# A change to a kernel

A Trainium2 kernel in Tile. Each change is traced through the code before it is run; then its result is given, and at the end why.

## The inputs

From the reference program:

~~~python
kernel_name = 'mk_conv_attn_hybrid_d2_conv_nchw256_1e4387'
~~~

The reference program's inputs, by name, type and shape:

~~~text
x: float32 [4, 256, 64, 64]
L0_conv_w_off: float32 [27, 256, 3, 3]
L0_conv_b_off: float32 [27]
L0_conv_w_conv: float32 [256, 256, 3, 3]
L1_attn_gamma: float32 [256]
L1_attn_beta: float32 [256]
L1_attn_Wq: float32 [256, 256]
L1_attn_Wk: float32 [256, 256]
L1_attn_Wv: float32 [256, 256]
L1_attn_Wg: float32 [256, 256]
L1_attn_bg: float32 [256]
L1_attn_Wo: float32 [256, 256]
L1_attn_bo: float32 [256]
L1_ffn_router_w: float32 [8, 256]
L1_ffn_w1: float32 [8, 256, 256]
L1_ffn_b1: float32 [8, 256]
L1_ffn_w2: float32 [8, 256, 256]
L1_ffn_b2: float32 [8, 256]
~~~

## The kernel

This version passes the check below. Parts that the changes do not touch are left out, as marked.

~~~python
import math
from contextlib import ExitStack
import concourse.bass as bass
import concourse.tile as tile
from concourse import mybir
from concourse.masks import make_identity
from concourse._compat import with_exitstack
F32 = mybir.dt.float32
I32 = mybir.dt.int32
AF = mybir.ActivationFunctionType
ALU = mybir.AluOpType
AX = mybir.AxisListType
PSUM = bass.MemoryType.PSUM
DRAM = bass.MemoryType.DRAM
P = 128
B, C, H, W = 4, 256, 64, 64
HW = H * W
NCH = C // P
K2 = 9
NR = HW // P
NOFF = 3 * K2
QUAD = 32
TH, TW = H + 3, W + 2
HEADS, DHEAD = 8, 32
NE = 8
BLK = 512
NT = BLK // P
RB = BLK // W
STEPS = NR * K2
NGB = 10
AHEAD = NGB + 1
LOAD_AHEAD = 6
FIRST = 32
PERIOD = 22
NBLK = HW // BLK
GROUP = 8
EPS = 1e-5
TOK = B * HW
CAP = TOK + BLK
NTILE = (2 * TOK + NE * (BLK - 1)) // BLK
NG = B * NT
ROW = C + 4
ATT_SCALE = 1.0 / math.sqrt(DHEAD) / math.sqrt(HW)
# ... lines 44 to 66 left out
):
    nc = tc.nc
    V, S, T, G = nc.vector, nc.scalar, nc.tensor, nc.gpsimd
    const = ctx.enter_context(tc.tile_pool(name="const", bufs=1))
    dram = ctx.enter_context(tc.tile_pool(name="dram", bufs=1, space=DRAM))
    ident = const.tile([P, P], F32, name="ident")
    make_identity(nc, ident)
    nhalf = const.tile([P, 4], F32, name="nhalf")
    G.memset(nhalf, -0.5)
    def block_diagonal(pool, name, size, value):
        m = pool.tile([P, P], F32, name=name)
# ... lines 78 to 88 left out
    def per_channel(ap, name):
        t = const.tile([P, NCH], F32, name=name)
        with nc.allow_non_contiguous_dma(reason="a small vector, one element per partition"):
            nc.sync.dma_start(t, ap.rearrange("(ch p) -> p ch", p=P))
        return t
    gamma_c = per_channel(gamma, "gamma_c")
    beta_c = per_channel(beta, "beta_c")
    bg_c = per_channel(bg, "bg_c")
    def load_weight(pool, ap, name):
        t = pool.tile([P, NCH, ap.shape[1]], F32, name=name)
        nc.sync.dma_start(t, ap.rearrange("(ch p) o -> p ch o", p=P))
        return t
    issued = []
    def in_turn(ins, others):
        for other in others:
            tc.add_manual_dep(
                ins.ins, other.ins.name,
                mybir.DependencyInfo(mybir.DependencyClass.NoSync, mybir.DependencyReason.DATA),
                reason="order of issue",
            )
    def rstd_of(pool, var, n, name, twice=False):
        ve = pool.tile([P, n], F32, name=f"{name}_ve", tag=f"ve{n}")
        if twice:
            V.tensor_scalar(ve, var, 1.0 + EPS, EPS * EPS, ALU.mult, ALU.add)
        else:
            V.tensor_scalar(ve, var, EPS, None, ALU.add)
        r = pool.tile([P, n], F32, name=f"{name}_rstd", tag=f"rstd{n}")
        issued.append(G.tensor_tensor(r, ve, nhalf[:, :n], ALU.pow))
        return r
    def layernorm(pool, dst, src, name, twice=False):
        st = pool.tile([P, NT, V.BN_STATS_DIM], F32, name=f"{name}_st", tag="ln_st")
        mv = pool.tile([P, NT, V.BN_AGGR_DIM], F32, name=f"{name}_mv", tag="ln_mv")
        for i in range(NT):
            V.bn_stats(st[:, i, :], src[:, i, :])
            V.bn_aggr(mv[:, i, :], st[:, i, :])
        r = rstd_of(pool, mv[:, :, 1], NT, name, twice)
        for i in range(NT):
            V.tensor_scalar(
                dst[:, i, :], src[:, i, :], mv[:, i, 0:1], r[:, i : i + 1],
                ALU.subtract, ALU.mult,
            )
    tables = [dram.tile([TH * TW, 2 * C], F32, name=f"table{b}") for b in range(B)]
    t1 = [
        [dram.tile([P, NT, C], F32, name=f"t1_{b}_{j}") for j in range(NBLK)]
        for b in range(B)
    ]
    with ExitStack() as actx:
        aw = actx.enter_context(tc.tile_pool(name="a_w", bufs=1))
        ax = actx.enter_context(tc.tile_pool(name="a_x", bufs=2))
        apad = actx.enter_context(tc.tile_pool(name="a_pad", bufs=2))
        ap_ = actx.enter_context(tc.tile_pool(name="a_params", bufs=2))
        atmp = actx.enter_context(tc.tile_pool(name="a_tmp", bufs=1))
        ag = actx.enter_context(tc.tile_pool(name="a_gather", bufs=1))
        asm = actx.enter_context(tc.tile_pool(name="a_sm", bufs=5))
        ast = actx.enter_context(tc.tile_pool(name="a_stage", bufs=2))
        ps_tp = actx.enter_context(tc.tile_pool(name="ps_tp", bufs=4, space=PSUM))
        ps_om = actx.enter_context(tc.tile_pool(name="ps_om", bufs=2, space=PSUM))
        ps_acc = actx.enter_context(tc.tile_pool(name="ps_acc", bufs=2, space=PSUM))
        group_mean = block_diagonal(aw, "group_mean", GROUP, 1.0 / GROUP)
        xraw = {}
        def load_image(b):
            t = ax.tile([P, NCH, HW], F32, name=f"xraw{b}", tag="xraw")
            for ch in range(NCH):
                for h in range(2):
                    cols = slice(h * HW // 2, (h + 1) * HW // 2)
                    nc.sync.dma_start(
                        t[:, ch, cols],
                        x[b, ch * P : (ch + 1) * P].rearrange("p h w -> p (h w)")[:, cols],
                    )
            xraw[b] = t
        load_image(0)
        woff_sb = aw.tile([P, NCH, 3, 3, QUAD], F32, name="woff_sb")
        V.memset(woff_sb, 0.0)
        for ch in range(NCH):
# ... lines 163 to 166 left out
        boff_sb = aw.tile([3 * QUAD, 1], F32, name="boff_sb")
        V.memset(boff_sb, 0.0)
        nc.sync.dma_start(boff_sb[QUAD : QUAD + NOFF], b_off.unsqueeze(1))
        tap_sum = aw.tile([3 * QUAD, NOFF], F32, name="tap_sum")
        for kj in range(3):
            ps = slice(kj * QUAD, (kj + 1) * QUAD)
            V.tensor_copy(tap_sum[ps], ident[ps, kj * QUAD : kj * QUAD + NOFF])
        ocs = [aw.tile([3 * QUAD, RB, W], F32, name=f"oc{n}") for n in range(2)]
        for oc in ocs:
            V.memset(oc, 0.0)
        wconv_sb = aw.tile([P, NCH, K2, C], F32, name="wconv_sb")
        nc.sync.dma_start(wconv_sb, w_conv.rearrange("(ch p) k o -> p ch k o", p=P))
        def entries(b):
            return tables[b].rearrange("(x y) (two c) -> y x two c", y=TH, two=2)
        zeros = aw.tile([P, 4 * C], F32, name="zeros")
        G.memset(zeros, 0.0)
        for b in range(B):
# ... lines 184 to 190 left out
        grid = aw.tile([P, 2, NR, K2], F32, name="grid")
        taps = aw.tile([P, 2, NR, K2], F32, name="taps")
        gi = atmp.tile([P, 2, NR, K2], I32, name="gi", tag="ki32")
# ... lines 194 to 198 left out
        ti = atmp.tile([P, 2, NR, K2], I32, name="ti", tag="ki32")
# ... lines 200 to 202 left out
        params = {}
        def pieces(b):
            out_ = []
            xr = xraw[b]
            st = asm.tile([P, NCH, NBLK, V.BN_STATS_DIM], F32, name=f"gst{b}", tag="gst", bufs=1)
            mv = asm.tile([P, NCH, V.BN_AGGR_DIM], F32, name=f"gmv{b}", tag="gmv", bufs=2)
            gm = asm.tile([P, NCH], F32, name=f"gm{b}", tag="gm", bufs=2)
            dv = asm.tile([P, NCH], F32, name=f"dv{b}", tag="dv", bufs=2)
            nb = asm.tile([P, NCH], F32, name=f"nb{b}", tag="nb", bufs=2)
            ve = asm.tile([P, NCH], F32, name=f"ve{b}", tag="gve", bufs=2)
            rs = asm.tile([P, NCH], F32, name=f"rs{b}", tag="grs", bufs=2)
            pm = []
            def stats(ch, j):
                V.bn_stats(st[:, ch, j, :], xr[:, ch, j * BLK : (j + 1) * BLK])
                if j == NBLK - 1:
                    V.bn_aggr(mv[:, ch, :], st[:, ch].rearrange("p j s -> p (j s)"))
            def group_of(src):
                pm.append(ps_om.tile([P, NCH], F32, name=f"pm{b}_{len(pm)}", tag="om"))
                T.matmul(pm[-1], group_mean, src, start=True, stop=True)
            def deviations():
                V.tensor_copy(gm, pm[0])
                V.tensor_tensor(dv, mv[:, :, 0], gm, ALU.subtract)
                V.tensor_tensor(dv, dv, dv, ALU.mult)
                V.tensor_tensor(dv, dv, mv[:, :, 1], ALU.add)
            def shift():
                V.scalar_tensor_tensor(nb, gm, -1.0, rs, ALU.mult, ALU.mult)
            n = FIRST
            for ch in range(NCH):
                for j in range(NBLK):
                    out_.append((n, lambda ch=ch, j=j: stats(ch, j)))
                    n += 1
# ... lines 234 to 244 left out
            om = atmp.tile([P, NR, NOFF], F32, name=f"om{b}", tag="om")
            def block(q):
                y0 = q * RB - 1
                lo, hi = max(y0, 0), min(y0 + RB + 2, H)
                t = {}
                def norm(ch):
                    if ch == 0:
                        t["xs"] = apad.tile(
                            [P, NCH, RB + 2, W], F32, name=f"xs{b}_{q}", tag="xs"
                        )
                        if lo > y0:
                            G.memset(t["xs"][:, :, 0, :], 0.0)
                        if hi < y0 + RB + 2:
                            G.memset(t["xs"][:, :, RB + 1, :], 0.0)
                    S.activation(
                        t["xs"][:, ch, lo - y0 : hi - y0], xrv[:, ch, lo:hi], AF.Identity,
                        bias=nb[:, ch : ch + 1], scale=rs[:, ch : ch + 1],
                    )
                def turn(i):
                    xc = t["xs"][:, :, 1 : RB + 1].rearrange("p ch y x -> p ch (y x)")
                    t["tp"] = ps_tp.tile([P, C], F32, name=f"tpx{b}_{q}_{i}", tag="tp")
                    for ch in range(NCH):
                        T.transpose(
                            t["tp"][:, ch * P : (ch + 1) * P], xc[:, ch, i::NT],
                            ident,
                        )
                def leave(i):
                    if i == 0:
                        t["zt"] = ast.tile([P, NT, C], F32, name=f"zt{b}_{q}", tag="zt")
                    zt = t["zt"]
                    S.copy(zt[:, i, :], t["tp"])
                    if i < NT - 1:
                        return
                    yy, quads = slice(q * RB + 1, (q + 1) * RB + 1), zt
                    nc.sync.dma_start(tv[yy, 0:W:NT, 1, :], quads[:, 0])
                    for i_ in range(NT - 1):
                        nc.sync.dma_start(
                            tv[yy, i_ + 1 : i_ + W - 2 : NT], quads[:, i_ : i_ + 2]
                        )
                    nc.sync.dma_start(tv[yy, NT : W + 1 : NT, 0, :], quads[:, NT - 1])
                def rows_of(n):
                    if n == 0:
                        t["po"] = ps_om.tile([3 * QUAD, RB, W], F32, name=f"po{b}_{q}", tag="om")
                    ch, ki = divmod(n, 3)
                    T.matmul(
                        t["po"], woff_sb[:, ch, ki].rearrange("p kj o -> p (kj o)"),
                        t["xs"][:, ch, ki : ki + RB],
                        start=(n == 0), stop=(n == NCH * 3 - 1),
                    )
                oc = ocs[q % 2]
                def shifted(kj):
                    ps = slice(kj * QUAD, (kj + 1) * QUAD)
                    to = slice(max(0, 1 - kj), W - max(0, kj - 1))
                    of = slice(max(0, kj - 1), W - max(0, 1 - kj))
                    S.activation(
                        oc[ps, :, to], t["po"][ps, :, of], AF.Identity, bias=boff_sb[ps]
                    )
                def summed(half):
                    if half == 0:
                        t["pt"] = ps_om.tile([P, NT, NOFF], F32, name=f"pt{b}_{q}", tag="om")
                    ocf = oc.rearrange("p y x -> p (y x)")
                    for i in range(half * 2, half * 2 + 2):
                        T.matmul(
                            t["pt"][:, i, :], ocf[:, i * P : (i + 1) * P], tap_sum,
                            start=True, stop=True,
                        )
                def kept():
                    V.tensor_copy(om[:, q * NT : (q + 1) * NT, :], t["pt"])
                at = n + q * PERIOD
                out_.append((at, lambda: norm(0)))
                out_.append((at + 1, lambda: norm(1)))
                for i in range(NT):
                    out_.append((at + 3 + 4 * i, lambda i=i: turn(i)))
                    out_.append((at + 4 + 4 * i, lambda i=i: leave(i)))
                for m in range(NCH * 3):
                    out_.append((at + 4 + 2 * m + m // 2, lambda m=m: rows_of(m)))
                for kj in range(3):
                    out_.append((at + 18 + kj, lambda kj=kj: shifted(kj)))
                out_.append((at + 22, lambda: summed(0)))
                out_.append((at + 23, lambda: summed(1)))
                out_.append((at + 24, kept))
            for q in range(NBLK):
                block(q)
            n += (NBLK - 1) * PERIOD + 25
            shape = [P, 2, NR, K2]
            t = {}
            def tmp(key, tag, dtype=F32, shape=shape):
                t[key] = atmp.tile(shape, dtype, name=f"{key}{b}", tag=tag)
                return t[key]
            def masked():
                S.activation(
                    tmp("mask", "mask", shape=[P, NR, K2]), om[:, :, 2 * K2 :], AF.Sigmoid
                )
            def placed():
                V.tensor_tensor(
                    tmp("pos", "pos"),
                    om[:, :, : 2 * K2].rearrange("p r (k two) -> p two r k", two=2),
                    grid, ALU.add,
                )
            def indexed():
                p0 = t["p0"]
                params[b] = [ap_.tile([P, NR, K2], I32, name=f"idx{b}", tag="idx")]
                V.tensor_scalar(
                    p0[:, 1], p0[:, 1], float(TH), float(TH + 1), ALU.mult, ALU.add
                )
                V.tensor_tensor(params[b][0], p0[:, 0], p0[:, 1], ALU.add)
            def weighted(corner):
                if corner == 0:
                    params[b].append(
                        ap_.tile([P, 4, NR, K2], F32, name=f"wts{b}", tag="wts")
                    )
                wy, wx = (("hi", "lo")[corner // 2], ("hi", "lo")[corner % 2])
                V.tensor_tensor(params[b][1][:, corner], t[wy][:, 0], t[wx][:, 1], ALU.mult)
            def both(key):
                V.tensor_tensor(t[key][:, 0], t[key][:, 0], t["mask"], ALU.mult)
            for fn in (
                placed,
                lambda: V.tensor_tensor(t["pos"], t["pos"], taps, ALU.add),
                lambda: V.tensor_scalar(t["pos"], t["pos"], -1.0, float(H), ALU.max, ALU.min),
                lambda: V.tensor_copy(tmp("pi", "ki32", I32), t["pos"]),
                lambda: V.tensor_copy(tmp("p0", "p0"), t["pi"]),
                lambda: V.tensor_tensor(tmp("over", "over"), t["p0"], t["pos"], ALU.is_gt),
                lambda: V.tensor_tensor(t["p0"], t["p0"], t["over"], ALU.subtract),
                lambda: V.tensor_tensor(tmp("lo", "over"), t["pos"], t["p0"], ALU.subtract),
                lambda: V.tensor_scalar(
                    tmp("hi", "pos"), t["lo"], -1.0, 1.0, ALU.mult, ALU.add
                ),
                indexed,
                lambda: both("hi"),
                lambda: both("lo"),
                *(lambda c=c: weighted(c) for c in range(4)),
            ):
                out_.append((n, fn))
                n += 1
            out_.append((n - 15, masked))
            assert n <= STEPS - AHEAD, n
            return out_
        def emit(todo):
            for _, fn in sorted(todo, key=lambda p: p[0]):
                fn()
        gs = [ag.tile([P, 4 * C], F32, name=f"g{i}") for i in range(NGB)]
        ss, tps, sTs, accs, outs, last_corner = {}, {}, {}, {}, {}, {}
        def split(n):
            b, m = divmod(n, STEPS)
            return b, *divmod(m, K2)
        def gather(n):
            b, r, k = split(n)
            g = G.indirect_dma_start(
                out=gs[n % NGB], out_offset=None, in_=tables[b],
                in_offset=bass.IndirectOffsetOnAxis(
                    ap=params[b][0][:, r, k : k + 1], axis=0
                ),
            )
            buffer = f"buffer {n % NGB}"
            tc.declare_no_dep(g.ins, group=buffer, reason="ordered by the last corner")
            tc.add_to_no_dep_group(buffer, g.ins)
            return g
        def corner0(n):
            b, r, k = split(n)
            ss[n] = asm.tile([P, C], F32, name=f"s{n}", tag="s")
            first = S.activation(
                ss[n], gs[n % NGB][:, :C], AF.Copy, scale=params[b][1][:, 0, r, k : k + 1]
            )
            tc.add_to_no_dep_group(f"buffer {n % NGB}", first.ins)
        def corner(n, c):
            if 0 <= n < B * STEPS:
                b, r, k = split(n)
                last_corner[n] = V.scalar_tensor_tensor(
                    ss[n], gs[n % NGB][:, c * C : (c + 1) * C],
                    params[b][1][:, c, r, k : k + 1], ss[n], ALU.mult, ALU.add,
                )
        def corners(n):
            corner(n, 1)
            corner(n - 1, 3)
            corner(n, 2)
        def turned(n):
            s = ss.pop(n)
            tps[n] = ps_tp.tile([P, C], F32, name=f"tps{n}", tag="tp")
            for ch in range(NCH):
                T.transpose(
                    tps[n][:, ch * P : (ch + 1) * P], s[:, ch * P : (ch + 1) * P], ident
                )
        def to_sbuf(n):
            sTs[n] = asm.tile([P, C], F32, name=f"sT{n}", tag="sT")
            S.copy(sTs[n], tps.pop(n))
        def product(n):
            b, r, k = split(n)
            if k == 0:
                accs[n // K2] = ps_acc.tile([P, C], F32, name=f"acc{b}_{r}", tag="acc")
# ... lines 434 to 445 left out
        def done(tile_):
            b, r = divmod(tile_, NR)
            if r % NT == 0:
                outs[b] = ast.tile([P, NT, C], F32, name=f"o{b}_{r}", tag="o")
            S.copy(outs[b][:, r % NT, :], accs.pop(tile_))
            if r % NT == NT - 1:
                nc.sync.dma_start(t1[b][r // NT], outs[b])
        emit(pieces(0))
        order = {nc.vector.engine, nc.scalar.engine, nc.tensor.engine, nc.gpsimd.engine}
        with tc.manual_schedule(engines=order):
# ... lines 456 to 462 left out
            todo = {}
            for n in range(total + 2):
                b, at = divmod(n + LOAD_AHEAD, STEPS)
                if at == 0 or n == 0:
                    if b + 1 < B:
                        load_image(b + 1)
                        for when, fn in pieces(b + 1):
                            todo.setdefault(b * STEPS + when, []).append(fn)
                if n + 3 < total:
                    corner0(n + 3)
# ... lines 473 to 483 left out
                if n % 2 == 0 and n + NGB < total:
                    g = gather(n + NGB)
                    tc.add_manual_dep(
# ... lines 487 to 493 left out
    state_pool = ctx.enter_context(tc.tile_pool(name="state", bufs=1))
    state = [
        [state_pool.tile([P, BLK * C // P], F32, name=f"st{b}_{j}") for j in range(NBLK)]
        for b in range(B)
    ]
    def channel_major(b, j):
        return state[b][j].rearrange("p (ch n) -> p ch n", ch=NCH)
    def token_major(b, j):
        return state[b][j].rearrange("p (t c) -> p t c", c=C)
    def transpose_in(psum_pool, src, name):
        for ch in range(NCH):
            tp = psum_pool.tile([P, BLK], F32, name=f"{name}_{ch}", tag="tp")
            for i in range(NT):
                T.transpose(
                    tp[:, i * P : (i + 1) * P], src[:, i, ch * P : (ch + 1) * P], ident
                )
            yield ch, tp
    att_pool = ctx.enter_context(tc.tile_pool(name="att", bufs=1))
    att = att_pool.tile([P, NCH, B, B], F32, name="att")
    def project(psum_pool, w, src, ch, name):
        ps = psum_pool.tile([P, BLK], F32, name=name, tag="mm")
        for ci in range(NCH):
            T.matmul(
                ps, w[:, ci, ch * P : (ch + 1) * P], src[:, ci, :],
                start=(ci == 0), stop=(ci == NCH - 1),
            )
        return ps
    with ExitStack() as bctx:
        bw = bctx.enter_context(tc.tile_pool(name="b_w", bufs=1))
        bt = bctx.enter_context(tc.tile_pool(name="b_t", bufs=3))
        bs = bctx.enter_context(tc.tile_pool(name="b_s", bufs=2))
        bqk = bctx.enter_context(tc.tile_pool(name="b_qk", bufs=2 * B + 3))
        ps_tp = bctx.enter_context(tc.tile_pool(name="ps_tpb", bufs=3, space=PSUM))
        ps_mm = bctx.enter_context(tc.tile_pool(name="ps_mmb", bufs=4, space=PSUM))
# ... lines 528 to 530 left out
        parts = bw.tile([P, NCH, B * B, NBLK], F32, name="parts")
        for j in range(NBLK):
            qs, ks = [], []
            for b in range(B):
                t = bt.tile([P, NT, C], F32, name=f"bt{b}_{j}", tag="t")
# ... lines 536 to 543 left out
                q = bqk.tile([P, NCH, BLK], F32, name=f"q{b}_{j}", tag="qk")
                k = bqk.tile([P, NCH, BLK], F32, name=f"k{b}_{j}", tag="qk")
# ... lines 546 to 550 left out
            for s_ in range(B):
                for t_ in range(B):
                    for ch in range(NCH):
                        junk = bs.tile([P, BLK], F32, name=f"junk{s_}{t_}{ch}_{j}", tag="junk")
# ... lines 555 to 559 left out
        per_ch = bw.tile([P, NCH, B * B], F32, name="per_ch")
        V.tensor_reduce(per_ch, parts, AX.X, ALU.add)
        pl = ps_mm.tile([P, NCH * B * B], F32, name="pl", tag="mm")
        T.matmul(pl, head_sum, per_ch.rearrange("p ch n -> p (ch n)"), start=True, stop=True)
        rows = NCH * B
        lg = bw.tile([P, rows, B], F32, name="lg")
        V.tensor_scalar(lg, pl.rearrange("p (r t) -> p r t", t=B), ATT_SCALE, None, ALU.mult)
        mx = bw.tile([P, rows], F32, name="mx")
# ... lines 568 to 578 left out
    xs_rows = dram.tile([NE * CAP + BLK, ROW], F32, name="xs_rows")
    ys_rows = dram.tile([2 * TOK, C], F32, name="ys_rows")
    route_pool = ctx.enter_context(tc.tile_pool(name="route", bufs=1))
    gates = route_pool.tile([P, NBLK, 2, NG], F32, name="gates")
    rank_i = route_pool.tile([P, NE], I32, name="rank_i")
    G.iota(rank_i, pattern=[[-1, NE]], base=NE, channel_multiplier=0)
    rank = route_pool.tile([P, NE], F32, name="rank")
    V.tensor_copy(rank, rank_i)
    base0_i = route_pool.tile([P, NE], I32, name="base0_i")
    G.iota(base0_i, pattern=[[CAP, NE]], base=0, channel_multiplier=0)
    base0 = route_pool.tile([P, NE], F32, name="base0")
    V.tensor_copy(base0, base0_i)
    ones = route_pool.tile([P, P], F32, name="ones")
    G.memset(ones, 1.0)
    earlier = route_pool.tile([P, P], F32, name="earlier")
# ... lines 594 to 598 left out
    not_earlier = route_pool.tile([P, P], F32, name="not_earlier")
    V.tensor_tensor(not_earlier, earlier, ones, ALU.subtract)
    same_expert = route_pool.tile([P, NE, NG], F32, name="same_expert")
    G.memset(same_expert, 1.0)
    G.memset(same_expert[:, :, 0:1], 0.0)
    place_i = route_pool.tile([P, NT], I32, name="place_i")
    G.iota(place_i, pattern=[[1, NT]], base=0, channel_multiplier=NT)
    place = route_pool.tile([P, NT, ROW - C], F32, name="place")
    G.memset(place, 0.0)
    V.tensor_copy(place[:, :, 0], place_i)
    def over_experts(ap):
        return ap.unsqueeze(2).to_broadcast([P, NG, NE])
    def over_tiles(ap):
        return ap.unsqueeze(1).to_broadcast([P, NG, NE])
    def first_max(pool, lg, name, which):
        m = pool.tile([P, NG], F32, name=f"m{which}_{name}", tag=f"top_m{which}")
        V.tensor_reduce(m, lg, AX.X, ALU.max)
        oh = pool.tile([P, NG, NE], F32, name=f"oh{which}_{name}", tag=f"top_oh{which}", bufs=1)
        V.tensor_tensor(oh, lg, over_experts(m), ALU.is_equal)
        V.tensor_tensor(oh, oh, over_tiles(rank), ALU.mult)
        mr = pool.tile([P, NG], F32, name=f"mr{which}_{name}", tag=f"top_mr{which}")
        V.tensor_reduce(mr, oh, AX.X, ALU.max)
        V.tensor_tensor(oh, oh, over_experts(mr), ALU.is_equal)
        return m, oh, mr
    with ExitStack() as bctx:
        bw = bctx.enter_context(tc.tile_pool(name="d_w", bufs=1))
        bt = bctx.enter_context(tc.tile_pool(name="d_t", bufs=2))
        bu = bctx.enter_context(tc.tile_pool(name="d_u", bufs=B + 2))
        bs = bctx.enter_context(tc.tile_pool(name="d_s", bufs=2))
        ps_mm = bctx.enter_context(tc.tile_pool(name="ps_mmd", bufs=4, space=PSUM))
        ps_tp = bctx.enter_context(tc.tile_pool(name="ps_tpd", bufs=2, space=PSUM))
        ps_s = bctx.enter_context(tc.tile_pool(name="ps_sd", bufs=1, space=PSUM))
# ... lines 631 to 634 left out
        bo_sb = bw.tile([P, C], F32, name="bo_sb")
# ... lines 636 to 638 left out
        def value(j, t_):
            if t_ == 0:
                for s_ in range(B):
                    os_[j, s_] = bt.tile(
# ... lines 643 to 652 left out
        def gate(j, b):
            g = gs[j, b] = bt.tile([P, NCH, BLK], F32, name=f"gate{b}_{j}", tag="g")
            for ch in range(NCH):
                S.activation(
                    g[:, ch, :],
                    project(ps_mm, wg_sb, channel_major(b, j), ch, f"pg{b}_{j}_{ch}"),
                    AF.Sigmoid, bias=bg_c[:, ch : ch + 1],
                )
        def residual(j, b):
            for i in range(0, NT, 2):
                t = ts[j, b, i] = bt.tile(
                    [P, 2, C], F32, name=f"dt{b}_{j}_{i}", tag="t", bufs=4
                )
                nc.sync.dma_start(t, t1[b][j][:, i : i + 2])
                V.tensor_tensor(t, t, bo_sb.unsqueeze(1).to_broadcast([P, 2, C]), ALU.add)
        def gated(j, b):
            o, g = os_[j, b], gs.pop((j, b))
            for ch in range(NCH):
                V.tensor_tensor(o[:, ch, :], o[:, ch, :], g[:, ch, :], ALU.mult)
        def output(j, b):
            o = os_.pop((j, b))
            for i in range(0, NT, 2):
                po = ps_mm.tile([P, 2, C], F32, name=f"po{b}_{j}_{i}", tag="mm")
                pos_[j, b, i] = po
                for n in range(2):
                    for ch in range(NCH):
                        T.matmul(
                            po[:, n, :], o[:, ch, (i + n) * P : (i + n + 1) * P],
                            wo_sb[:, ch, :], start=(ch == 0), stop=(ch == NCH - 1),
                        )
        def added(j, b):
            t2 = token_major(b, j)
            for i in range(0, NT, 2):
                V.tensor_tensor(
                    t2[:, i : i + 2, :], pos_.pop((j, b, i)), ts.pop((j, b, i)), ALU.add
                )
        def stats(j, b):
            t2 = token_major(b, j)
            st = bs.tile([P, NT, V.BN_STATS_DIM], F32, name=f"l3st{b}_{j}", tag="ln_st")
            mv = bs.tile([P, NT, V.BN_AGGR_DIM], F32, name=f"l3mv{b}_{j}", tag="ln_mv")
            for i in range(NT):
                V.bn_stats(st[:, i, :], t2[:, i, :])
                V.bn_aggr(mv[:, i, :], st[:, i, :])
            r = rstd_of(bs, mv[:, :, 1], NT, f"l3_{b}_{j}")
            in_turn(issued[-1], scattered)
            scattered.clear()
            lns[j, b] = r, mv
        def shift(j, b):
            r, mv = lns[j, b]
            nb = bs.tile([P, NT], F32, name=f"l3nb{b}_{j}", tag="ln_nb")
            V.scalar_tensor_tensor(nb, mv[:, :, 0], -1.0, r, ALU.mult, ALU.mult)
            lns[j, b] = r, nb
            u = us[j, b] = bu.tile([P, NT, ROW], F32, name=f"u{b}_{j}", tag="u")
            V.tensor_scalar(
                u[:, :, C:], place, float((b * NBLK + j) * BLK), None, ALU.add
            )
        def normed(j, b):
            t2, u = token_major(b, j), us[j, b]
            r, nb = lns.pop((j, b))
            for i in range(NT):
                S.activation(
                    u[:, i, :C], t2[:, i, :], AF.Identity,
                    bias=nb[:, i : i + 1], scale=r[:, i : i + 1],
                )
        def turned(j, b):
            uT = uTs[j, b] = bt.tile([P, NCH, BLK], F32, name=f"uT{b}_{j}", tag="uT", bufs=1)
            for ch, tp in transpose_in(ps_tp, us[j, b], f"tpu{b}_{j}"):
                S.copy(uT[:, ch, :], tp)
        def logits(j, b):
            uT = uTs.pop((j, b))
            pr = ps_s.tile([NE, BLK], F32, name=f"pr{b}_{j}", tag="small")
            for ch in range(NCH):
                T.matmul(
                    pr, rw_sb[:, ch, :], uT[:, ch, :], start=(ch == 0), stop=(ch == NCH - 1),
                )
            lTs[j, b] = bs.tile([NE, BLK], F32, name=f"lT{b}_{j}", tag="lT", bufs=1)
            S.copy(lTs[j, b], pr)
        def logits_back(j, b):
            lT = lTs.pop((j, b))
            if b == 0:
                pls[j] = ps_s.tile([P, NG, NE], F32, name=f"pl{j}", tag="pl")
            for i in range(NT):
                T.transpose(
                    pls[j][:, b * NT + i, :], lT[:, i * P : (i + 1) * P], ident[:NE, :NE]
                )
        picked = {}
        def pick(j):
            lg = bs.tile([P, NG, NE], F32, name=f"lg{j}", tag="lg", bufs=1)
# ... lines 741 to 744 left out
            dl = bs.tile([P, NG], F32, name=f"dl{j}", tag="dl")
# ... lines 746 to 750 left out
            c = bs.tile([P, NE, NG], F32, name=f"c{j}", tag="c", bufs=1)
            V.tensor_tensor(c.rearrange("p e n -> p n e"), oh1, oh2, ALU.add)
            upto = bs.tile([P, NE, NG], F32, name=f"upto{j}", tag="upto", bufs=1)
# ... lines 754 to 759 left out
        def count(j):
            c, upto, oh1, oh2 = picked[j]
            pp = ps_s.tile([P, NE * NG + NE], F32, name=f"pp{j}", tag="small")
            of_tiles = pp[:, : NE * NG]
            T.matmul(of_tiles, ones, upto.rearrange("p e n -> p (e n)"), start=True, stop=False)
            T.matmul(
                of_tiles, not_earlier, c.rearrange("p e n -> p (e n)"), start=False, stop=True
            )
            T.matmul(pp[:, NE * NG :], ones, upto[:, :, NG - 1], start=True, stop=True)
            picked[j] = pp, oh1, oh2
        waiting = []
        scattered = []
        def placed(j):
            pp, oh1, oh2 = picked.pop(j)
            base = bases[j - 1]
            pos = bs.tile([P, NG, NE], F32, name=f"pos{j}", tag="lg", bufs=1)
            V.tensor_tensor(
                pos, pp[:, : NE * NG].rearrange("p (e n) -> p n e", n=NG), over_tiles(base),
                ALU.add,
            )
            after = bs.tile([P, NE], F32, name=f"base{j}", tag="base")
            V.tensor_tensor(after, pp[:, NE * NG :], base, ALU.add)
            bases[j] = after
            slots = bs.tile([P, 2, NG], I32, name=f"slots{j}", tag="slots")
            for k, oh in enumerate((oh1, oh2)):
                V.tensor_tensor(oh, oh, pos, ALU.mult)
                row = bs.tile([P, NG], F32, name=f"row{j}_{k}", tag="row")
                V.tensor_reduce(row, oh, AX.X, ALU.add)
                V.tensor_copy(slots[:, k], row)
            waiting.extend((us[j, n // NT], slots, n, k) for n in range(NG) for k in range(2))
        def scatter(most):
            for _ in range(min(most, len(waiting))):
                u, slots, n, k = waiting.pop(0)
                s = G.indirect_dma_start(
                    out=xs_rows,
                    out_offset=bass.IndirectOffsetOnAxis(ap=slots[:, k, n : n + 1], axis=0),
                    in_=u[:, n % NT, :], in_offset=None,
                )
                in_turn(s, issued[-1:])
                scattered.append(s)
                tc.declare_no_dep(s.ins, group="scatter", reason="disjoint rows")
                tc.add_to_no_dep_group("scatter", s.ins)
        def block(j):
            now, last = j < NBLK, j > 0
            if last:
# ... lines 805 to 879 left out
        ends = route_pool.tile([P, NE], I32, name="ends")
        V.tensor_copy(ends, base)
        V.tensor_tensor(base, base, base0, ALU.subtract)
        nt = route_pool.tile([P, NE], I32, name="nt")
# ... lines 884 to 886 left out
    plan = ctx.enter_context(tc.tile_pool(name="plan", bufs=1))
    no_rows = plan.tile([P, NT, ROW], F32, name="no_rows")
    G.memset(no_rows, 0.0)
    V.tensor_scalar(no_rows[:, :, C], place_i, float(TOK), None, ALU.add)
    ntf = plan.tile([P, NE], F32, name="ntf")
    V.tensor_copy(ntf, nt)
    cum = plan.tile([P, NE], F32, name="cum")
# ... lines 894 to 898 left out
    tile_i = plan.tile([P, NTILE], I32, name="tile_i")
    G.iota(tile_i, pattern=[[1, NTILE]], base=0, channel_multiplier=0)
    tile_f = plan.tile([P, NTILE], F32, name="tile_f")
    V.tensor_copy(tile_f, tile_i)
    past = plan.tile([P, NTILE, NE], F32, name="past")
# ... lines 904 to 907 left out
    ef = plan.tile([P, NTILE], F32, name="ef")
# ... lines 909 to 912 left out
    off = plan.tile([P, NTILE], F32, name="off")
# ... lines 914 to 919 left out
    tile_row = plan.tile([P, NTILE], I32, name="tile_row")
    V.tensor_copy(tile_row, off)
    tile_e = plan.tile([P, NTILE], I32, name="tile_e")
    V.tensor_copy(tile_e, ef)
    tile_rank = plan.tile([P, NTILE], F32, name="tile_rank")
    V.tensor_scalar(tile_rank, ef, -1.0, float(NE), ALU.mult, ALU.add)
    mw = ctx.enter_context(tc.tile_pool(name="m_w", bufs=3))
    mt = ctx.enter_context(tc.tile_pool(name="m_t", bufs=3))
    ps_tp = ctx.enter_context(tc.tile_pool(name="ps_tpm", bufs=3, space=PSUM))
    ps_h = ctx.enter_context(tc.tile_pool(name="ps_hm", bufs=2, space=PSUM))
    ps_y = ctx.enter_context(tc.tile_pool(name="ps_ym", bufs=3, space=PSUM))
    def fetch(q):
        e = nc.sync.value_load(tile_e[0:1, q : q + 1], min_val=0, max_val=NE - 1)
        row = nc.sync.value_load(tile_row[0:1, q : q + 1], min_val=0, max_val=NE * CAP)
        xt = mt.tile([P, NT, ROW], F32, name=f"xt{q}", tag="xt", bufs=4)
# ... lines 935 to 937 left out
        w1_sb = mw.tile([P, NCH, C], F32, name=f"w1_{q}", tag="w1")
        w2_sb = mw.tile([P, NCH, C], F32, name=f"w2_{q}", tag="w2")
# ... lines 940 to 943 left out
        b1_sb = mw.tile([P, NCH, 1], F32, name=f"b1_{q}", tag="b1")
# ... lines 945 to 948 left out
        b2_sb = mw.tile([P, C], F32, name=f"b2_{q}", tag="b2")
# ... lines 950 to 952 left out
    def turned_in(q):
        xt = fetched[q][0]
        xT = xTs[q] = mt.tile([P, NCH, BLK], F32, name=f"xT{q}", tag="xT", bufs=2)
        for ch, tp in transpose_in(ps_tp, xt, f"tpx{q}"):
            V.tensor_copy(xT[:, ch, :], tp)
        second = mt.tile([P, NT], F32, name=f"second{q}", tag="second")
        V.tensor_scalar(
            second, xt[:, :, C + 1], tile_rank[:, q : q + 1], float(TOK),
            ALU.not_equal, ALU.mult,
        )
        to = places[q] = mt.tile([P, NT], I32, name=f"to{q}", tag="to", bufs=8)
        V.tensor_tensor(to, second, xt[:, :, C], ALU.add)
    def expert(q):
        xt, w1_sb, w2_sb, b1_sb, b2_sb = fetched[q]
        xT = xTs.pop(q)
        hT = mt.tile([P, NCH, BLK], F32, name=f"hT{q}", tag="hT", bufs=2)
        for f in range(NCH):
            ph = ps_h.tile([P, BLK], F32, name=f"ph{q}_{f}", tag="h")
# ... lines 971 to 978 left out
        y = mt.tile([P, NT, C], F32, name=f"y{q}", tag="y", bufs=4)
        for i in range(0, NT, 2):
            py = ps_y.tile([P, 2, C], F32, name=f"py{q}_{i}", tag="y")
# ... lines 982 to 993 left out
        to = places.pop(q)
# ... lines 995 to 1023 left out
    for j in range(NBLK):
        for b in range(B):
            r = token_major(b, j)
            for k in range(2):
                yk = mt.tile([P, NT, C], F32, name=f"yk{b}_{j}_{k}", tag="y", bufs=4)
# ... lines 1029 to 1035 left out
            oT = mt.tile([P, NCH, BLK], F32, name=f"oT{b}_{j}", tag="hT", bufs=2)
# ... lines 1037 to 1044 left out
def kernel(**inputs):
# ... lines 1046 to 1071 left out
    for name, v in laid.items():
        v = np.ascontiguousarray(v)
        arrays[f"in_{name}"] = v
        args.append(
            nc.dram_tensor(f"in_{name}", v.shape, mybir.dt.from_np(v.dtype), kind="ExternalInput").ap()
        )
    args.append(nc.dram_tensor("out_0", (B, C, H, W), F32, kind="ExternalOutput").ap())
# ... lines 1079 to 1083 left out
~~~

## The check

Each version is built for the chip and then run in the instruction-level simulator with its race detector on. The run must end, and the outputs must be finite and agree with the reference within bounds. A version can fail by a data race, a semaphore race, a deadlock, NaN or inf, wrong values, a read of memory that it has not written, or a refusal by the build. The simulator fills memory that was never written with NaN and refuses most reads of bytes that still belong to an earlier tile. Tile gives a tile its slot at its first write; tiles of one tag take their slots in the order in which the code first writes them, while other ready work may be reordered; a deadlock over slots is found when the kernel is built. The race detector takes semaphore waits and drains, with what follows from them, as order. Queue order serves between TensorE's matmuls and transposes, except in the row-tile case below; on another engine it does not order a compute instruction's write after an earlier compute instruction's read, whatever the distance. It also counts as data races, when nothing orders them, two engines on one PSUM bank and 32-partition quadrant, reads included; two matmuls from different row tiles of one tiling mode into one bank and quadrant; and two Pool instructions in which different Q7 cores both read or both write the same 16 partitions, the cores being counted from each operand's start partition. A wait on an engine's compute instruction covers its earlier compute instructions. Most reads of SBUF or PSUM bytes last written under another tensor's name are refused, padding included.

## Change 1, to the kernel above

~~~diff
--- before.py
+++ after.py
@@ -91,9 +91,6 @@
         with nc.allow_non_contiguous_dma(reason="a small vector, one element per partition"):
             nc.sync.dma_start(t, ap.rearrange("(ch p) -> p ch", p=P))
         return t
-    gamma_c = per_channel(gamma, "gamma_c")
-    beta_c = per_channel(beta, "beta_c")
-    bg_c = per_channel(bg, "bg_c")
     def load_weight(pool, ap, name):
         t = pool.tile([P, NCH, ap.shape[1]], F32, name=name)
         nc.sync.dma_start(t, ap.rearrange("(ch p) o -> p ch o", p=P))
@@ -171,7 +168,7 @@
         for kj in range(3):
             ps = slice(kj * QUAD, (kj + 1) * QUAD)
             V.tensor_copy(tap_sum[ps], ident[ps, kj * QUAD : kj * QUAD + NOFF])
-        ocs = [aw.tile([3 * QUAD, RB, W], F32, name=f"oc{n}") for n in range(2)]
+        ocs = [aw.tile([3 * QUAD, RB, W], F32, name=f"oc{n}") for n in range(3)]
         for oc in ocs:
             V.memset(oc, 0.0)
         wconv_sb = aw.tile([P, NCH, K2, C], F32, name="wconv_sb")
@@ -180,7 +177,7 @@
             return tables[b].rearrange("(x y) (two c) -> y x two c", y=TH, two=2)
         zeros = aw.tile([P, 4 * C], F32, name="zeros")
         G.memset(zeros, 0.0)
-        for b in range(B):
+        def borders(b):
             tv = entries(b)
             zv = zeros.rearrange("p (a two c) -> p a two c", a=2, two=2)
             nc.sync.dma_start(tv[0], zv[:TW, 0])
@@ -202,7 +199,7 @@
         V.tensor_copy(taps, ti)
         params = {}
         def pieces(b):
-            out_ = []
+            first, later = [], []
             xr = xraw[b]
             st = asm.tile([P, NCH, NBLK, V.BN_STATS_DIM], F32, name=f"gst{b}", tag="gst", bufs=1)
             mv = asm.tile([P, NCH, V.BN_AGGR_DIM], F32, name=f"gmv{b}", tag="gmv", bufs=2)
@@ -227,6 +224,7 @@
             def shift():
                 V.scalar_tensor_tensor(nb, gm, -1.0, rs, ALU.mult, ALU.mult)
             n = FIRST
+            out_ = later if b else first
             for ch in range(NCH):
                 for j in range(NBLK):
                     out_.append((n, lambda ch=ch, j=j: stats(ch, j)))
@@ -242,24 +240,29 @@
             n += 8
             xrv = xr.rearrange("p ch (h w) -> p ch h w", w=W)
             tv = entries(b)
-            om = atmp.tile([P, NR, NOFF], F32, name=f"om{b}", tag="om")
-            def block(q):
+            om = atmp.tile([P, NR, NOFF], F32, name=f"om{b}", tag="om") if b else None
+            def block(q, at, table=True, offsets=True, alone=False):
+                out_ = [] if alone else later
                 y0 = q * RB - 1
                 lo, hi = max(y0, 0), min(y0 + RB + 2, H)
                 t = {}
+                between = "" if table else "_"
                 def norm(ch):
                     if ch == 0:
                         t["xs"] = apad.tile(
-                            [P, NCH, RB + 2, W], F32, name=f"xs{b}_{q}", tag="xs"
+                            [P, NCH, RB + 2, W], F32, name=f"xs{b}_{q}{between}",
+                            tag=f"xs{between}", bufs=2 if table else 1,
                         )
                         if lo > y0:
                             G.memset(t["xs"][:, :, 0, :], 0.0)
                         if hi < y0 + RB + 2:
                             G.memset(t["xs"][:, :, RB + 1, :], 0.0)
-                    S.activation(
-                        t["xs"][:, ch, lo - y0 : hi - y0], xrv[:, ch, lo:hi], AF.Identity,
-                        bias=nb[:, ch : ch + 1], scale=rs[:, ch : ch + 1],
-                    )
+                    to, of = t["xs"][:, ch, lo - y0 : hi - y0], xrv[:, ch, lo:hi]
+                    scale, bias = rs[:, ch : ch + 1], nb[:, ch : ch + 1]
+                    if alone:
+                        V.tensor_scalar(to, of, scale, bias, ALU.mult, ALU.add)
+                    else:
+                        S.activation(to, of, AF.Identity, bias=bias, scale=scale)
                 def turn(i):
                     xc = t["xs"][:, :, 1 : RB + 1].rearrange("p ch y x -> p ch (y x)")
                     t["tp"] = ps_tp.tile([P, C], F32, name=f"tpx{b}_{q}_{i}", tag="tp")
@@ -291,7 +294,7 @@
                         t["xs"][:, ch, ki : ki + RB],
                         start=(n == 0), stop=(n == NCH * 3 - 1),
                     )
-                oc = ocs[q % 2]
+                oc = ocs[q % 2 if table else 2]
                 def shifted(kj):
                     ps = slice(kj * QUAD, (kj + 1) * QUAD)
                     to = slice(max(0, 1 - kj), W - max(0, kj - 1))
@@ -309,76 +312,118 @@
                             start=True, stop=True,
                         )
                 def kept():
-                    V.tensor_copy(om[:, q * NT : (q + 1) * NT, :], t["pt"])
-                at = n + q * PERIOD
+                    of[q] = om[:, rows_in(q), :] if b else atmp.tile(
+                        [P, NT, NOFF], F32, name=f"om{b}_{q}", tag="om_", bufs=2
+                    )
+                    V.tensor_copy(of[q], t["pt"])
                 out_.append((at, lambda: norm(0)))
                 out_.append((at + 1, lambda: norm(1)))
-                for i in range(NT):
-                    out_.append((at + 3 + 4 * i, lambda i=i: turn(i)))
-                    out_.append((at + 4 + 4 * i, lambda i=i: leave(i)))
-                for m in range(NCH * 3):
-                    out_.append((at + 4 + 2 * m + m // 2, lambda m=m: rows_of(m)))
-                for kj in range(3):
-                    out_.append((at + 18 + kj, lambda kj=kj: shifted(kj)))
-                out_.append((at + 22, lambda: summed(0)))
-                out_.append((at + 23, lambda: summed(1)))
-                out_.append((at + 24, kept))
+                if table:
+                    for i in range(NT):
+                        out_.append((at + 3 + 4 * i, lambda i=i: turn(i)))
+                        out_.append((at + 4 + 4 * i, lambda i=i: leave(i)))
+                if offsets:
+                    for m in range(NCH * 3):
+                        out_.append((at + 4 + 2 * m + m // 2, lambda m=m: rows_of(m)))
+                    for kj in range(3):
+                        out_.append((at + 18 + kj, lambda kj=kj: shifted(kj)))
+                    out_.append((at + 22, lambda: summed(0)))
+                    out_.append((at + 23, lambda: summed(1)))
+                    out_.append((at + 24, kept))
+                return out_
+            of = {}
+            def rows_in(q):
+                return slice(q * NT, (q + 1) * NT)
+            def positions(rows, given, at, each):
+                name = f"{b}_{rows.start}"
+                nr = rows.stop - rows.start
+                shape = [P, 2, nr, K2]
+                t = {}
+                def tmp(key, tag, dtype=F32, shape=shape):
+                    t[key] = atmp.tile(shape, dtype, name=f"{key}{name}", tag=tag)
+                    return t[key]
+                def masked():
+                    S.activation(
+                        tmp("mask", "mask", shape=[P, nr, K2]), given()[:, :, 2 * K2 :],
+                        AF.Sigmoid,
+                    )
+                def placed():
+                    V.tensor_tensor(
+                        tmp("pos", "pos"),
+                        given()[:, :, : 2 * K2].rearrange("p r (k two) -> p two r k", two=2),
+                        grid[:, :, rows], ALU.add,
+                    )
+                def indexed():
+                    p0 = t["p0"]
+                    V.tensor_scalar(
+                        p0[:, 1], p0[:, 1], float(TH), float(TH + 1), ALU.mult, ALU.add
+                    )
+                    V.tensor_tensor(params[b][0][:, rows], p0[:, 0], p0[:, 1], ALU.add)
+                def weighted(corner):
+                    wy, wx = (("hi", "lo")[corner // 2], ("hi", "lo")[corner % 2])
+                    V.tensor_tensor(
+                        params[b][1][:, corner, rows], t[wy][:, 0], t[wx][:, 1], ALU.mult
+                    )
+                def both(key):
+                    V.tensor_tensor(t[key][:, 0], t[key][:, 0], t["mask"], ALU.mult)
+                def add(a, c):
+                    V.tensor_tensor(a, a, c, ALU.add)
+                def clamp():
+                    V.tensor_scalar(t["pos"], t["pos"], -1.0, float(H), ALU.max, ALU.min)
+                def compare():
+                    V.tensor_tensor(tmp("over", "over"), t["p0"], t["pos"], ALU.is_gt)
+                def rest():
+                    V.tensor_tensor(tmp("lo", "over"), t["pos"], t["p0"], ALU.subtract)
+                def other():
+                    V.tensor_scalar(tmp("hi", "pos"), t["lo"], -1.0, 1.0, ALU.mult, ALU.add)
+                done_ = []
+                for i, fn in enumerate((
+                    placed,
+                    lambda: add(t["pos"], taps[:, :, rows]),
+                    clamp,
+                    lambda: V.tensor_copy(tmp("pi", "ki32", I32), t["pos"]),
+                    lambda: V.tensor_copy(tmp("p0", "p0"), t["pi"]),
+                    compare,
+                    lambda: V.tensor_tensor(t["p0"], t["p0"], t["over"], ALU.subtract),
+                    rest,
+                    other,
+                    indexed,
+                    lambda: both("hi"),
+                    lambda: both("lo"),
+                    *(lambda c=c: weighted(c) for c in range(4)),
+                )):
+                    done_.append((at + i // each, fn))
+                done_.append((at + 1, masked))
+                return done_
+            def place_for():
+                params[b] = (
+                    ap_.tile([P, NR, K2], I32, name=f"idx{b}", tag="idx"),
+                    ap_.tile([P, 4, NR, K2], F32, name=f"wts{b}", tag="wts"),
+                )
+            if b:
+                for q in range(NBLK):
+                    block(q, n + q * PERIOD)
+                n += (NBLK - 1) * PERIOD + 25
+                later.append((n - 1, place_for))
+                later.extend(positions(slice(0, NR), lambda: om, n, 1))
+                assert n + 16 <= STEPS - AHEAD, n
+                return later
+            place_for()
             for q in range(NBLK):
-                block(q)
-            n += (NBLK - 1) * PERIOD + 25
-            shape = [P, 2, NR, K2]
-            t = {}
-            def tmp(key, tag, dtype=F32, shape=shape):
-                t[key] = atmp.tile(shape, dtype, name=f"{key}{b}", tag=tag)
-                return t[key]
-            def masked():
-                S.activation(
-                    tmp("mask", "mask", shape=[P, NR, K2]), om[:, :, 2 * K2 :], AF.Sigmoid
-                )
-            def placed():
-                V.tensor_tensor(
-                    tmp("pos", "pos"),
-                    om[:, :, : 2 * K2].rearrange("p r (k two) -> p two r k", two=2),
-                    grid, ALU.add,
-                )
-            def indexed():
-                p0 = t["p0"]
-                params[b] = [ap_.tile([P, NR, K2], I32, name=f"idx{b}", tag="idx")]
-                V.tensor_scalar(
-                    p0[:, 1], p0[:, 1], float(TH), float(TH + 1), ALU.mult, ALU.add
-                )
-                V.tensor_tensor(params[b][0], p0[:, 0], p0[:, 1], ALU.add)
-            def weighted(corner):
-                if corner == 0:
-                    params[b].append(
-                        ap_.tile([P, 4, NR, K2], F32, name=f"wts{b}", tag="wts")
-                    )
-                wy, wx = (("hi", "lo")[corner // 2], ("hi", "lo")[corner % 2])
-                V.tensor_tensor(params[b][1][:, corner], t[wy][:, 0], t[wx][:, 1], ALU.mult)
-            def both(key):
-                V.tensor_tensor(t[key][:, 0], t[key][:, 0], t["mask"], ALU.mult)
-            for fn in (
-                placed,
-                lambda: V.tensor_tensor(t["pos"], t["pos"], taps, ALU.add),
-                lambda: V.tensor_scalar(t["pos"], t["pos"], -1.0, float(H), ALU.max, ALU.min),
-                lambda: V.tensor_copy(tmp("pi", "ki32", I32), t["pos"]),
-                lambda: V.tensor_copy(tmp("p0", "p0"), t["pi"]),
-                lambda: V.tensor_tensor(tmp("over", "over"), t["p0"], t["pos"], ALU.is_gt),
-                lambda: V.tensor_tensor(t["p0"], t["p0"], t["over"], ALU.subtract),
-                lambda: V.tensor_tensor(tmp("lo", "over"), t["pos"], t["p0"], ALU.subtract),
-                lambda: V.tensor_scalar(
-                    tmp("hi", "pos"), t["lo"], -1.0, 1.0, ALU.mult, ALU.add
-                ),
-                indexed,
-                lambda: both("hi"),
-                lambda: both("lo"),
-                *(lambda c=c: weighted(c) for c in range(4)),
-            ):
-                out_.append((n, fn))
-                n += 1
-            out_.append((n - 15, masked))
-            assert n <= STEPS - AHEAD, n
-            return out_
+                early = q < 2
+                later_ = block(q, n + 6 * q, offsets=early, alone=True)
+                if early:
+                    later_.extend(
+                        positions(rows_in(q), lambda q=q: of[q], n + 6 * q + 25, 1)
+                    )
+                first.extend(later_)
+            for q in range(2, NBLK):
+                at = (q - 2) * NT * K2 + 12
+                block(q, at, table=False)
+                later.extend(positions(rows_in(q), lambda q=q: of[q], at + 25, 2))
+                assert at + 33 <= q * NT * K2 - AHEAD, q
+            emit(first)
+            return later
         def emit(todo):
             for _, fn in sorted(todo, key=lambda p: p[0]):
                 fn()
@@ -450,7 +495,10 @@
             S.copy(outs[b][:, r % NT, :], accs.pop(tile_))
             if r % NT == NT - 1:
                 nc.sync.dma_start(t1[b][r // NT], outs[b])
-        emit(pieces(0))
+        borders(0)
+        todo = {}
+        for when, fn in pieces(0):
+            todo.setdefault(when, []).append(fn)
         order = {nc.vector.engine, nc.scalar.engine, nc.tensor.engine, nc.gpsimd.engine}
         with tc.manual_schedule(engines=order):
             total = B * STEPS
@@ -460,12 +508,12 @@
                 corner0(n)
             for n in range(2):
                 corners(n)
-            todo = {}
             for n in range(total + 2):
                 b, at = divmod(n + LOAD_AHEAD, STEPS)
                 if at == 0 or n == 0:
                     if b + 1 < B:
                         load_image(b + 1)
+                        borders(b + 1)
                         for when, fn in pieces(b + 1):
                             todo.setdefault(b * STEPS + when, []).append(fn)
                 if n + 3 < total:
@@ -518,6 +566,9 @@
                 start=(ci == 0), stop=(ci == NCH - 1),
             )
         return ps
+    gamma_c = per_channel(gamma, "gamma_c")
+    beta_c = per_channel(beta, "beta_c")
+    bg_c = per_channel(bg, "bg_c")
     with ExitStack() as bctx:
         bw = bctx.enter_context(tc.tile_pool(name="b_w", bufs=1))
         bt = bctx.enter_context(tc.tile_pool(name="b_t", bufs=3))
~~~

### Trace

1. The diff, hunk by hunk.
 - The `gamma_c`, `beta_c`, `bg_c` loads move below `project` (const pool, SBUF).
 - `ocs` has three tiles instead of two (+2048 B per partition).
 - The border stores become `borders(b)`, called for image 0 before the loop and for image b+1 at its load.
 - `pieces` splits its work into `first` and `later`, and `om` is not made for image 0.
 - `block` takes `at`, `table`, `offsets` and `alone`. A new tag `xs_` has one buffer, and lone blocks normalise on Vector.
 - Blocks with `table` set pick `ocs[q % 2]`, offset-only blocks `ocs[2]`.
 - `kept` writes into a dict `of`; image 0 gets a tag `om_` with two buffers.
 - `positions(rows, given, at, each)` replaces the whole-image parameter chain. Its scratch tags `mask`, `pos`, `ki32`, `p0`, `over` are in `atmp`, `bufs=1`.
 - `place_for` allocates `idx` and `wts`.
 - Image 0 calls `emit(first)` and returns `later`, which fills `todo` before the loop.

2. Moved vectors. Are they read before the load? The printed read of `bg_c` is in `gate`, in the later `d_w` section, and the loads precede the `b_w` section. The printed readers all follow the loads.

3. SBUF space in phase A, bytes per partition.
 - `a_w`: 512 + 2304 + 32 + 128 + 3·2048 + 18432 + 4096 + 2304 + 2304 = 36256.
 - `a_x`: 65536. `a_pad`: 2·5120 + 5120 = 15360. `a_params`: 2·(1152 + 4608) = 11520.
 - `a_tmp`: 2304 + 3456 + 1152 + 2304 + 2304 + 2304 + 2·432 = 14688.
 - `a_gather`: 40960. `a_sm`: 5120 + 5120 + 384 + 6·2·32 = 11008. `a_stage`: 16384.
 - `const`: 512 + 32, plus 96 if the three moved vectors count.
 - The total is 212352. The Trainium skill (SBUF) gives 224 KiB minus 16 KiB of descriptor scratch, about 208 KiB. That leaves about 500 bytes on the printed tiles, so no overflow is shown. A hidden tile in left-out lines cannot be counted.

4. PSUM. The pools stay 4 + 2 + 2 = 8 banks, with no new tag.

5. Names. Does `of` clash? `norm` and `shifted` bind their own local `of`. `kept` only subscripts, so it uses the dict made by `of = {}`, which runs before any `block` call. The `given` lambdas bind `q=q`. This closes.

6. Lone `norm`. `V.tensor_scalar(to, of, scale, bias, ALU.mult, ALU.add)` has SBUF operands and two `[P, 1]` F32 scalars of one dtype, which the Trainium skill (VectorE) allows. It computes x·rs + nb, as the activation does.

7. The `xs` slots in `emit(first)`. Let n be the start of the blocks; block q starts at n + 6q. Block 0 reads `xs` in `turn(3)` at n+15 and `rows_of(5)` at n+4+10+2 = n+16. Block 2 first writes its `xs` at n+12, with two buffers, so that write precedes the last reads of the slot's owner. Is this a cycle? TensorE is another engine, so ready TensorE work can pass the blocked Vector write. Block 0's readers need `tp` and `po` slots only. `turn(3)` of block 0 and `turn(0)` of block 2 both have key n+15, and the stable sort puts block 0 first. `zt` is alike: block 0's `leave(3)` and block 2's `leave(0)` share n+16 in that order. Block 3 against block 1 shifts everything by 6. No cycle here.

8. The `om` PSUM tag in `first`. `po0` starts at n+4 and is last read at n+20; `po1` runs from n+10 to n+26; `pt0` starts at n+22 and `pt1` at n+28. Each `pt` follows the release of a `po`. This closes.

9. The scratch tags in `emit(first)`. `positions` is called for q = 0 at A = n+25 and for q = 1 at A+6, both with `each=1`. The chain has sixteen entries: `placed` 0, taps 1, clamp 2, `pi` 3, `p0` 4, `compare` 5, subtract 6, `rest` 7, `other` 8, `indexed` 9, `both` 10 and 11, `weighted` 12 to 15. After the sort the two chains interleave:
 - tag `pos`: `pos`0 at A, `pos`1 at A+6, `hi`0 at A+8, `hi`1 at A+14;
 - tag `over`: `over`0 at A+5, `lo`0 at A+7, `over`1 at A+11, `lo`1 at A+13.

10. Can one slot per tag carry that order? `pos`0 is last read by `rest` of q = 0, `tmp("lo", "over"), t["pos"], t["p0"]`, at A+7. `pos`1 at A+6 waits for it. `rest` may be reordered ahead, since `over`0's last read is the subtract at A+6 of chain 0, and that needs nothing from `pos`1. So `lo`0 takes the `over` slot, `pos`0 is released, and `pos`1 takes the `pos` slot.

11. The next `pos` tile is `hi`0, written by `other`: `V.tensor_scalar(tmp("hi", "pos"), t["lo"], ...)`. It needs `pos`1 released.
 - `pos`1 is read by `compare` and `rest` of q = 1.
 - `compare` of q = 1 writes `tmp("over", "over")`, so it needs the `over` slot that `lo`0 holds.
 - `lo`0 is read by `other` of q = 0, by `both("lo")` and by the `weighted` calls, so it is held at least until `other` of q = 0 has run.
 - `other` of q = 0 is the instruction waiting for `pos`1.
 This is a closed cycle: `hi`0 → `pos`1's release → `compare` 1 → `lo`0's release → `hi`0.

12. Can reordering escape it? Only if `hi`0 took the slot before `pos`1. Tiles of one tag are first written in the order in which the code writes them, and the sorted code writes `pos`1 at A+6 and `hi`0 at A+8. Do the pools have a spare buffer? `atmp` is opened with `bufs=1` and `tmp` passes no `bufs`. Only `om_` overrides it. The smaller shape does not help, as a slot holds one tile. The cycle stands.

13. Does the same happen in `later`? Image 0 blocks q = 2..7 start at (q-2)·36 + 12 and their chains run from at+25 to at+32 with `each=2`. The next chain starts 36 later, so they do not overlap. The last ends at 5·36+12+32 = 224. Image 1's chain begins after seven periods of 22 and 25 more, past 32+16+8+154+25 = 235. No overlap.

14. The `om` PSUM tag in the loop: each image holds one bank from at+4 to at+20 and again from at+22 to at+24. Its next `po` comes at at+26, so two images need at most two banks from blocks. The `pm` calls of image 1 are in left-out lines. The single `xs_` buffer and `ocs[2]` are reused 36 steps apart, against a use of 23.

15. Forecast. Moved loads, names, operands and PSUM count close. Space is tight but fits on the printed tiles. The one fault found is the slot cycle over `pos` and `over` between the chains of q = 0 and q = 1. It depends on no timing, only on the sorted write order and `bufs=1`. The build should find it as a deadlock, before any value is computed.

Verdict before the run: it deadlocks (chance of passing: 5 in 100).

### Result

The version deadlocked.

~~~text
DeadlockException: Deadlock detected!
Tile mask0_4_389 (needed by I-390, InstActivation from kernel.py::346) is waiting for a slot of tag 'mask' of pool 'a_tmp' (bufs=1); all of that tag's slots are held by mask0_0_341.
Tile hi0_0_392 (needed by I-393, InstTensorScalarPtr from kernel.py::378) is waiting for a slot of tag 'pos' of pool 'a_tmp' (bufs=1); all of that tag's slots are held by pos0_4_380.
Tile over0_4_420 (needed by I-421, InstTensorTensor from kernel.py::374) is waiting for a slot of tag 'over' of pool 'a_tmp' (bufs=1); all of that tag's slots are held by lo0_0_386.
Tile xraw2_5605 (needed by I-5606, InstDMACopy from kernel.py::151) is waiting for a slot of tag 'xraw' of pool 'a_x' (bufs=2); all of that tag's slots are held by xraw0_140, xraw1_560.
If the tiles on a line above must be live at the same time, raise bufs= for their tag or give some of them another tag.
  line 1130, in kernel: with tile.TileContext(nc) as tc:
~~~

## Trying a fix

Step 11 found this cycle. The message's `hi0_0` waits on `pos0_4`, and `over0_4` waits on `lo0_0`. `mask0_4` behind `mask0_0` is the same overlap. The key `n + 6 * q + 25` sets it; the second sixteen-entry chain must start 16 keys later, adding no space.

~~~diff
--- before.py
+++ after.py
@@ -415,5 +415,5 @@
                 if early:
                     later_.extend(
-                        positions(rows_in(q), lambda q=q: of[q], n + 6 * q + 25, 1)
+                        positions(rows_in(q), lambda q=q: of[q], n + 16 * q + 25, 1)
                     )
                 first.extend(later_)
~~~

The first chain takes keys n+25 to n+40 and the second n+41 to n+56, so each scratch tile's last read is written before the next tile of its tag. `of[1]` is filled at n+30. No tile or byte is added, and the loop's chains keep their keys. The `xraw2` line looks like a follower, since image 0 is last normalised at step 193. The 640 spare bytes and a fault hidden in the loop remain the risks. Chance of passing: 84 in 100.

The patched version passed the check.

The run confirms that spacing the two chains ends the deadlock within the check; the patched version was not run on a chip. The patch cures the fault and gives up the two chains' overlap. "must start 16 keys later" is false: 15 keys also clear the reuse, the last read of `hi`0 being at A+14. "640 spare bytes" is about 450 with `om_` padded. Separate scratch tags would be another place: a `pos` or `over` tile of four rows is 288 bytes, against about 450 spare on the printed tiles.

## Why change 1 failed

The check's slot rule decides the case: tiles of one tag are first written in the order of the sorted code, and a `bufs=1` tag holds one tile until its last use, here a read. Reordering other ready work cannot exchange `pos`1 and `hi`0. The kernel before the change ran a single whole-image chain for image 0 in `emit(pieces(0))`, so no second chain stood inside it.

On a chip. The build stops while the instructions are being ordered, so no program exists and nothing reaches a chip.

The trace in hindsight. Steps 9 to 12 decided it. Two numbers are wrong, and neither touches the verdict. Step 3 counts the two `om_` buffers at 432 bytes each, although it pads other small tiles to 32 bytes; padded they are 448, so the total is 212384 and about 450 bytes remain. Step 14 puts the next `po` of each image at at+26, which holds for the period of 22; for image 0, whose blocks are 36 steps apart, it comes at at+40. Step 9 leaves out tag `mask`, written at A+1 and A+7 while `mask`0 is read at A+10 and A+11. The `xraw` line was not foreseen as a consequence. The patched version settles the doubts of steps 3, 7, 13 and 14 as far as the check goes: the space fits, and the `xs`, `zt` and PSUM slots of the lone blocks, with image 0's later chains, do not deadlock. Steps 3 and 14 had left-out lines beneath them.

To carry over. When a change splits one chain into several that are sorted by step number, compare the chain's length with the offset between starts (16 steps against 6 here) and list the first writes per `bufs=1` tag in sorted order. An offset below the length is a reason to look, not yet a fault: from 8 keys on, `hi`0 sorts ahead of `pos`1 and this cycle does not form. A cycle across two tags, such as `pos` and `over` here, can close even if each tag alone looks harmless.
